# Attention output kept transposed per head, output projection and residual tail rebuilt, and score ring renumbered for the final stretch

A Trainium2 kernel in raw Bass, reviewed for correctness before it was run.

## The reference

~~~python
import numpy as np
import jax
import jax.numpy as jnp
def _softmax(x, axis=-1):
    return jax.nn.softmax(x, axis=axis)
def _gelu(x):
    return jax.nn.gelu(x, approximate=True)
def _silu(x):
    return jax.nn.silu(x)
def _sigmoid(x):
    return jax.nn.sigmoid(x)
def _layernorm(x, axis=-1, eps=1e-05):
    m = jnp.mean(x, axis=axis, keepdims=True)
    v = jnp.var(x, axis=axis, keepdims=True)
    return (x - m) / jnp.sqrt(v + eps)
def _scatter_add(tgt, idx, src, axis=0):
    return tgt.at[idx].add(src)
def _segment_sum(src, seg, n):
    return jax.ops.segment_sum(src, seg, n)
kernel_name = 'mk_prb_d1_jaxref_r4_e43d69'
def setup_inputs(seed: int=0):
    np.random.seed(seed)
    _w = jnp.asarray
    def _L0_attn_setup():
        import jax, jax.numpy as jnp
        import numpy as np
        import math
        D_MODEL = 256
        NUM_HEADS = 16
        D_HEAD = D_MODEL // NUM_HEADS
        N_FREQ = D_HEAD // 2 + 1
        COMPRESSION_RATIO = 0.5
        def _spectral_filter(t, mask):
            tf = jnp.fft.rfft(t, axis=-1)
            tf = tf * mask
            return jnp.fft.irfft(tf, n=t.shape[-1], axis=-1).astype(t.dtype)
        key = jax.random.key(seed)
        k_x, k_qkv, k_out, k_b, k_m = jax.random.split(key, 5)
        B, S = (2, 512)
        x = jax.random.normal(k_x, (B, S, D_MODEL), dtype=jnp.float32)
        w_qkv = jax.random.normal(k_qkv, (D_MODEL, 3 * D_MODEL), dtype=jnp.float32) / math.sqrt(D_MODEL)
        w_out = jax.random.normal(k_out, (D_MODEL, D_MODEL), dtype=jnp.float32) / math.sqrt(D_MODEL)
        b_out = jax.random.normal(k_b, (D_MODEL,), dtype=jnp.float32) * 0.01
        init_logit = math.log(COMPRESSION_RATIO / (1.0 - COMPRESSION_RATIO))
        mask_logits = init_logit + 0.1 * jax.random.normal(k_m, (N_FREQ,), dtype=jnp.float32)
        return {'x': x, 'w_qkv': w_qkv, 'w_out': w_out, 'b_out': b_out, 'mask_logits': mask_logits}
    _L0_attn_in = _L0_attn_setup()
    def _L0_ffn_setup():
        import jax, jax.numpy as jnp
        import numpy as np
        import math
        BETA = 0.9
        THRESHOLD = 1.0
        NUM_STEPS = 5
        ALPHA = 2.0
        @jax.custom_vjp
        def spike_fn(u):
            return (u > 0).astype(u.dtype)
        def _spike_fwd(u):
            return (spike_fn(u), u)
        def _spike_bwd(u, g):
            s = jnp.pi / 2.0 * ALPHA * u
            return (g * (ALPHA / 2.0) / (1.0 + s * s),)
        spike_fn.defvjp(_spike_fwd, _spike_bwd)
        key = jax.random.key(seed)
        k1, k2, k3 = jax.random.split(key, 3)
        n_embd = 256
        x = jax.random.normal(k1, (4, 512, n_embd), dtype=jnp.float32)
        W_fc = jax.random.normal(k2, (4 * n_embd, n_embd), dtype=jnp.float32) / math.sqrt(n_embd)
        W_proj = jax.random.normal(k3, (n_embd, 4 * n_embd), dtype=jnp.float32) / math.sqrt(4 * n_embd)
        return {'x': x, 'W_fc': W_fc, 'W_proj': W_proj}
    _L0_ffn_in = _L0_ffn_setup()
    _d = {'L0_attn_x': _L0_attn_in['x'], 'L0_attn_w_qkv': _L0_attn_in['w_qkv'], 'L0_attn_w_out': _L0_attn_in['w_out'], 'L0_attn_b_out': _L0_attn_in['b_out'], 'L0_attn_mask_logits': _L0_attn_in['mask_logits'], 'L0_ffn_W_fc': _L0_ffn_in['W_fc'], 'L0_ffn_W_proj': _L0_ffn_in['W_proj']}
    _x0 = _d['L0_attn_x']
    _d['L0_attn_x'] = jax.random.normal(jax.random.fold_in(jax.random.key(seed), 1), (2, 2048, 256), dtype=_x0.dtype)
    del _x0
    return _d
def reference(L0_attn_x, L0_attn_w_qkv, L0_attn_w_out, L0_attn_b_out, L0_attn_mask_logits, L0_ffn_W_fc, L0_ffn_W_proj):
    def _L0_attn_ref(x, w_qkv, w_out, b_out, mask_logits):
        import jax, jax.numpy as jnp
        import numpy as np
        import math
        D_MODEL = 256
        NUM_HEADS = 16
        D_HEAD = D_MODEL // NUM_HEADS
        N_FREQ = D_HEAD // 2 + 1
        COMPRESSION_RATIO = 0.5
        def _spectral_filter(t, mask):
            tf = jnp.fft.rfft(t, axis=-1)
            tf = tf * mask
            return jnp.fft.irfft(tf, n=t.shape[-1], axis=-1).astype(t.dtype)
        B, S, D = x.shape
        H, dh = (NUM_HEADS, D_HEAD)
        qkv = x @ w_qkv
        q, k, v = jnp.split(qkv, 3, axis=-1)
        to_heads = lambda t: t.reshape(B, S, H, dh).transpose(0, 2, 1, 3)
        q, k, v = (to_heads(q), to_heads(k), to_heads(v))
        mask = jax.nn.sigmoid(mask_logits)
        q = _spectral_filter(q, mask)
        k = _spectral_filter(k, mask)
        scores = jnp.einsum('bhqd,bhkd->bhqk', q, k) / math.sqrt(dh)
        attn = jax.nn.softmax(scores, axis=-1)
        out = jnp.einsum('bhqk,bhkd->bhqd', attn, v)
        out = out.transpose(0, 2, 1, 3).reshape(B, S, D)
        return out @ w_out + b_out
    def _L0_ffn_ref(x, W_fc, W_proj):
        import jax, jax.numpy as jnp
        import numpy as np
        import math
        BETA = 0.9
        THRESHOLD = 1.0
        NUM_STEPS = 5
        ALPHA = 2.0
        @jax.custom_vjp
        def spike_fn(u):
            return (u > 0).astype(u.dtype)
        def _spike_fwd(u):
            return (spike_fn(u), u)
        def _spike_bwd(u, g):
            s = jnp.pi / 2.0 * ALPHA * u
            return (g * (ALPHA / 2.0) / (1.0 + s * s),)
        spike_fn.defvjp(_spike_fwd, _spike_bwd)
        h = jnp.square(jax.nn.relu(jnp.einsum('bsd,fd->bsf', x, W_fc)))
        y = jnp.einsum('bsf,df->bsd', h, W_proj)
        def step(mem, _):
            reset = jax.lax.stop_gradient(spike_fn(mem - THRESHOLD))
            mem_new = BETA * mem + y - reset * THRESHOLD
            spk = spike_fn(mem_new - THRESHOLD)
            return (mem_new, spk)
        mem0 = jnp.zeros_like(y)
        _, spks = jax.lax.scan(step, mem0, None, length=NUM_STEPS)
        return jnp.sum(spks, axis=0) / NUM_STEPS
    x = L0_attn_x
    xn = _layernorm(x, axis=-1)
    x = x + _L0_attn_ref(xn, L0_attn_w_qkv, L0_attn_w_out, L0_attn_b_out, L0_attn_mask_logits) + _L0_ffn_ref(xn, L0_ffn_W_fc, L0_ffn_W_proj)
    return x
_drawn_inputs = setup_inputs
def setup_inputs(seed=0):
    import zlib
    import numpy as np
    out = dict(_drawn_inputs(seed))
    spreads = {}
    factors = {'L0_attn_b_out': 7.009, 'L0_attn_mask_logits': 35.705}
    for name, (base, spread) in spreads.items():
        noise = np.random.default_rng([zlib.crc32(name.encode()), seed]).standard_normal(out[name].shape)
        drawn = base * np.exp(spread * noise) if base else spread * noise
        out[name] = jnp.asarray(drawn.astype(out[name].dtype))
    for name, factor in factors.items():
        out[name] = (out[name] * factor).astype(out[name].dtype)
    return out
~~~

## The kernel before

This version passed the check below.

Parts that the change does not touch are left out, as marked.

~~~python
from contextlib import ExitStack
import numpy as np
import concourse.bass as bass
from concourse import mybir
P = 128
B, S, D = 2, 2048, 256
H, DH = 16, 16
F = 4 * D
NF = DH // 2 + 1
TOK = B * S
KC = D // P
NT = TOK // P
TB = S // P
BLK = 512
NB = TOK // BLK
KT = BLK // P
QB = 2 * H * DH // P
FC = F // P
HALF = S // 2
ROWS = 4 * DH + 2
UNITS = 2 * TB
STEPS = 2 * TB
LEAD = 8
FIRST_MAX = 2 * (UNITS - LEAD)
LAG = 2
FIRST = 6
PS = 4
QK_BANKS = 2
AHEAD = [0, 4, 8, 8]
USES = 3
STACK = 6 * 16
SIDE = 4 * DH
SPIKES = 5
BETA = 0.9
EPS = 1e-5
SCALE = float(DH) ** -0.5
# ... lines 37 to 39 left out
ALU = mybir.AluOpType
ACT = mybir.ActivationFunctionType
AX = mybir.AxisListType.X
def build(nc, x, wqk, wv, wout, bout, logits, wfc, wproj, basis, eye, out):
    with ExitStack() as ctx:
        def sb(name, shape, dt=F32):
            return ctx.enter_context(nc.sbuf_tensor(name, shape, dt))
        def sem(name):
            return ctx.enter_context(nc.semaphore(name))
        qk_dram = nc.dram_tensor("qk_scratch", [2, H, 2, DH, TOK], F32, kind="Internal").ap()
        zero_dram = nc.dram_tensor("zero_scratch", [2, S], F32, kind="Internal").ap()
        xnT = sb("xnT", [P, KC, TOK])
        v_all = sb("v_all", [P, NT, D])
        attn = sb("attn", [P, NT, D])
        counts = sb("counts", [P, NT, D], BF16)
        qst = [sb(f"qst{i}", [ROWS, S], F32R) for i in range(2)]
        kst = [sb(f"kst{i}", [ROWS, S], F32R) for i in range(2)]
        qup = sb("qup", [P, S], F32R)
        kup = [sb(f"kup{i}", [P, HALF], F32R) for i in range(2)]
        probs = sb("probs", [P, PS, HALF])
# ... lines 60 to 64 left out
        ident = sb("ident", [P, P])
        relu_sb = sb("relu_sb", [P, FC, P])
        hid_sb = sb("hid_sb", [P, FC, P])
        y_sb = sb("y_sb", [P, D])
        lif = sb("lif", [P, 7, D])
        o_sb = sb("o_sb", [P, 2, TB // 2, 32])
        pmax = sb("pmax", [P, TB, 4])
        nmax = sb("nmax", [P, 8])
        shift = sb("shift", [P, 32])
        shiftT = sb("shiftT", [P, 32])
        rden = sb("rden", [P, TB // 2])
        stats = sb("stats", [P, KT, 6])
        meanvar = sb("meanvar", [P, KT, 2])
        rstd = sb("rstd", [P, 5, KT])
        carrier = sb("carrier", [P, 2])
        filt = sb("filt", [P, 3, NF])
        x_in = attn[:, 0:2 * KT, :].rearrange("p (b k) d -> p b k d", b=2)
        x_norm = attn[:, 2 * KT:4 * KT, :].rearrange("p (b k) d -> p b k d", b=2)
        xb = probs[:, 0:2, :].rearrange("p b (c t) -> p b c t", c=KC)
        hilo = [t.rearrange("p (c t) -> p c t", c=2) for t in
                (probs[:, 2, :], probs[:, 3, :], relu_sb[:, :, :].rearrange("p f t -> p (f t)"),
                 hid_sb[:, :, :].rearrange("p f t -> p (f t)"))]
        early = counts[:, :, :].bitcast(F32).rearrange("p a b -> p (a b)")
        basis_sb = early[:, 0:NF * P].rearrange("p (f e) -> p f e", f=NF)
# ... lines 89 to 92 left out
        at += KC * QB * P
        wv_sb = early[:, at:at + KC * D].rearrange("p (c e) -> p c e", c=KC)
        at += KC * D
        filter_sb = early[:, at:at + P]
        assert at + 2 * P <= NT * D // 2
        filter_acc = [filter_sb, early[:, at + P:at + 2 * P]]
        x_end = [t[:, :, :].rearrange("p f t -> p (f t)").rearrange("p (k d) -> p k d", k=KT)
                 for t in (relu_sb, hid_sb)]
        attn_end = v_all[:, 0:2 * KT, :].rearrange("p (b k) d -> p b k d", b=2)
        attnT_end = v_all[:, 2 * KT:4 * KT, :].rearrange("p (b k) d -> p b (k d)", b=2)
        out_end = v_all[:, 4 * KT:6 * KT, :].rearrange("p (b k) d -> p b k d", b=2)
        ring = ctx.enter_context(nc.psum_tensor("ring", [P, 3, HALF], F32))
        banks = ctx.enter_context(nc.psum_tensor("banks", [P, 2, BLK], F32))
        po, misc = banks[:, 0, :], banks[:, 1, :]
        even_slot, max_slot, odd_slot = (ring[:, k, :] for k in range(3))
        end_slot = [even_slot, odd_slot]
        def score_slot(g):
            return ring[:, (4 * (g // 2) + g % 2) % 3, :]
        def unit_slot(g):
            return ring[:, (4 * (g // 2) + 2 + g % 2) % 3, :]
        mx = max_slot.rearrange("p (c e) -> p c e", c=2)
        proj_end = [max_slot.rearrange("p (k d) -> p k d", k=KT),
                    banks[:, :, :].rearrange("p b (c d) -> p (b c) d", c=2)]
        ident_in = sem("ident_in")
        logits_in = sem("logits_in")
        const_in = sem("const_in")
        late_in = sem("late_in")
        preset = sem("preset")
        zero_out = sem("zero_out")
# ... lines 122 to 156 left out
        misc_taken = sem("misc_taken")
        den_ready = sem("den_ready")
        normalised = sem("normalised")
        squared = sem("squared")
        lif_step = sem("lif_step")
        lif_done = sem("lif_done")
        end_x = [sem(f"end_x{i}") for i in range(2)]
        end_staged = sem("end_staged")
        end_spikes = sem("end_spikes")
        end_tr = sem("end_tr")
        end_trT = sem("end_trT")
        end_proj = sem("end_proj")
        end_base = sem("end_base")
        end_sum = sem("end_sum")
        end_out = [sem(f"end_out{i}") for i in range(2)]
        x_blocks = x.rearrange("b (n k p) d -> (b n) p k d", k=KT, p=P)
        out_blocks = out.rearrange("b (n k p) d -> (b n) p k d", k=KT, p=P)
        def use(i, k):
            return USES * i + 2 + k
        DOWN, UP_A, UP_B = range(USES)
        def qk_psum(w):
# ... lines 178 to 180 left out
        def _(sp):
            def load_x(t, p):
                sp.dma_start(x_in[:, p], x_blocks[t]).then_inc(x_landed[p], 16)
            load_x(0, 0)
            sp.dma_start(filt[:, 0, :], logits.partition_broadcast(P)).then_inc(logits_in, 16)
            sp.dma_start(ident[:], eye).then_inc(ident_in, 16)
            sp.dma_start(basis_sb, basis).then_inc(const_in, 16)
            sp.dma_start(wqk_raw, wqk).then_inc(const_in, 16)
# ... lines 189 to 195 left out
            def store_block(t):
                for w in range(QB):
                    g = w % 2
                    sp.wait_ge(lo_done, QB * t + w + 1 + QK_BANKS)
                    for part in range(2):
                        dst = qk_dram[w // 2, g * 8:(g + 1) * 8, part, :, bass.ds(t * BLK, BLK)]
                        sp.dma_start(dst, hilo[w][:, part, :]).then_inc(stored[w], 16)
            def load_stack(h, b):
                tok = slice(b * S, (b + 1) * S)
                for part in range(2):
                    for dup in range(2):
                        r = (2 * part + dup) * DH
                        sp.dma_start(qst[b][r:r + DH, :].bitcast(F32), qk_dram[0, h, part, :, tok]).then_inc(stack_in[b], 16)
                for dup in range(2):
                    r = dup * 2 * DH
                    src = qk_dram[1, h, :, :, tok].rearrange("r d t -> (r d) t")
                    sp.dma_start(kst[b][r:r + 2 * DH, :].bitcast(F32), src).then_inc(stack_in[b], 16)
            def load_upper_keys(h, b):
                for dup in range(2):
                    r = SIDE + dup * 2 * DH
                    src = qk_dram[1, h, :, :, b * S:(b + 1) * S].rearrange("r d (u c e) -> (r d) u c e", u=2, c=2)
                    sp.dma_start(kup[b][r:r + 2 * DH, :].rearrange("p (u e) -> p u e", u=2).bitcast(F32),
                                 src[:, :, 1, :]).then_inc(kup_in[b], 16)
            def load_upper_queries(h, b, half):
                cols = slice(half * HALF, (half + 1) * HALF)
                for part in range(2):
                    for dup in range(2):
                        r = SIDE + (2 * part + dup) * DH
                        src = qk_dram[0, h, part, :, b * S + half * HALF:b * S + (half + 1) * HALF]
                        sp.dma_start(qup[r:r + DH, cols].bitcast(F32), src).then_inc(qup_in[half], 16)
            def store_shift(n, b, half):
                sp.wait_ge(shift_turned, n + 1)
                cols = slice(half * HALF, (half + 1) * HALF)
                dst = qst[b][4 * DH:ROWS, cols].rearrange("r (t j q) -> r t j q", j=4, q=32)
                for j in range(4):
                    sp.dma_start(dst[:, :, j, :].bitcast(F32), shiftT[32 * j:32 * j + 16, :]).then_inc(shift_in, 16)
            def next_x(t, p):
                sp.wait_ge(ln_done, t + 1)
                load_x(t + 2, p)
            with sp.Fori(0, NB // 4) as n:
                for p in range(2):
                    next_x(2 * n + p, p)
                    store_block(2 * n + p)
            for t in range(NB // 2, NB):
# ... lines 240 to 250 left out
                if t == NB // 2:
                    sp.dma_start(wfc_sb[:], wfc.rearrange("(c p) e -> p c e", p=P)).then_inc(late_in, 16)
                if t == NB // 2 + 1:
                    sp.dma_start(wproj_sb[:], wproj.rearrange("(c p) e -> p c e", p=P)).then_inc(late_in, 16)
                if t == NB // 2 + 2:
                    sp.dma_start(wout_sb[:], wout.rearrange("(c p) e -> p c e", p=P)).then_inc(late_in, 16)
                    sp.dma_start(bout_sb[:], bout.partition_broadcast(P)).then_inc(late_in, 16)
            store_shift(0, 0, 0)
            for w in range(QB):
                sp.wait_ge(stored[w], 32 * (NB + 1))
            def head(h, b, last=False):
                i = 2 * h + b
                if not last:
                    sp.wait_ge(exp_done, STEPS * i + 2)
                    load_stack(h + b, 1 - b)
                    load_upper_keys(h + b, 1 - b)
                    load_upper_queries(h + b, 1 - b, 0)
                store_shift(2 * i + 1, b, 1)
                if not last:
                    sp.wait_ge(mx_ready, FIRST_MAX + STEPS * i + LEAD)
                    load_upper_queries(h + b, 1 - b, 1)
                    store_shift(2 * i + 2, 1 - b, 0)
            for h in range(H - 1):
                for b in range(B):
                    head(h, b)
            head(H - 1, 0)
            head(H - 1, 1, last=True)
            def end_load(t, p):
                sp.dma_start(x_end[p], x_blocks[t]).then_inc(end_x[p], 16)
            sp.wait_ge(misc_full, use(NT - 1, DOWN) + 1)
            end_load(0, 0)
            end_load(1, 1)
            def end_store(t, p):
                sp.wait_ge(end_sum, t + 3)
                sp.dma_start(out_blocks[t], out_end[:, p]).then_inc(end_out[p], 16)
            with sp.Fori(0, NB // 2 - 1) as n:
                for p in range(2):
                    t = 2 * n + p
                    sp.wait_ge(end_spikes, t + 1)
                    end_load(t + 2, p)
                    end_store(t, p)
            for t in range(NB - 2, NB):
                end_store(t, t % 2)
            for p in range(2):
                sp.wait_ge(end_out[p], 16 * (NB // 2 + 1))
        @block.gpsimd
        def _(pool):
            pool.memset(probs[0:1, 3, :], 0.0).then_inc(preset, 1)
            pool.wait_ge(preset, 1)
            pool.memset(lif[:, 4, :], 0.0).then_inc(preset, 1)
            for i in range(2):
# ... lines 302 to 309 left out
            pool.sem_inc(lo_done, QK_BANKS)
            pool.sem_inc(mx_taken, 2)
            pool.sem_inc(exp_done, 2)
            pool.sem_inc(pv_done, PS)
            for w in range(QB):
                pool.sem_inc(stored[w], 32)
            for s in range(2):
                pool.sem_inc(end_out[s], 16)
            pool.sem_inc(squared, 2)
            for free in (v_taken, lif_done):
                pool.sem_inc(free, 1)
            for free in (end_tr, end_trT, end_proj, end_sum):
                pool.sem_inc(free, 2)
            with pool.Fori(0, NB // 2) as n:
                for p in range(2):
                    t = 2 * n + p
                    pool.wait_ge(xb_ready, t + 1)
                    pool.tensor_copy(xnT[:, :, bass.ds(t * BLK, BLK)], xb[:, p]).then_inc(xnt_copied, 1)
            def stage_v(h, b, after):
                pool.wait_ge(pv_done, after)
                pool.tensor_copy(vst[b][:, :, 0:DH],
                                 v_all[:, b * TB:(b + 1) * TB, bass.ds(h * DH, DH)]).then_inc(vst_ready, 1)
            pool.wait_ge(v_taken, NB + 1)
            stage_v(0, 0, PS)
            mem, decayed, upd, acc, zeros, *spks = (lif[:, k, :] for k in range(7))
            LIF_LINKS = 4 * (SPIKES - 1) + 2
            def square(tile, part, k):
                c = slice(part * FC // 2, (part + 1) * FC // 2)
                pool.wait_ge(misc_taken, use(tile - 1, k) + 1)
                pool.tensor_tensor(hid_sb[:, c], relu_sb[:, c], relu_sb[:, c], ALU.mult).then_inc(squared, 1)
            square(0, 0, UP_A)
            def head(h, b, last=False):
# ... lines 342 to 345 left out
                n = LIF_LINKS * i
                pool.wait_ge(misc_taken, use(i, DOWN) + 1)
                pool.tensor_tensor(acc, zeros, zeros, ALU.add)
                pool.tensor_scalar(spks[0], y_sb[:], 1.0, None, ALU.is_gt)
                pool.tensor_scalar(decayed, y_sb[:], BETA, None, ALU.mult).then_inc(lif_step, 1)
                for step in range(1, SPIKES):
                    pool.wait_ge(lif_step, n + 1)
                    pool.tensor_tensor(upd, decayed, y_sb[:], ALU.add).then_inc(lif_step, 1)
                    pool.wait_ge(lif_step, n + 2)
                    pool.tensor_tensor(mem, upd, spks[(step + 1) % 2], ALU.subtract).then_inc(lif_step, 1)
                    pool.wait_ge(lif_step, n + 3)
                    pool.tensor_tensor(acc, acc, spks[(step + 1) % 2], ALU.add).then_inc(lif_step, 1)
                    pool.tensor_scalar(spks[step % 2], mem, 1.0, None, ALU.is_gt)
                    pool.tensor_scalar(decayed, mem, BETA, None, ALU.mult).then_inc(lif_step, 1)
                    n += 4
                pool.wait_ge(lif_step, n + 1)
                pool.tensor_tensor(acc, acc, spks[(SPIKES - 1) % 2], ALU.add).then_inc(lif_step, 1)
                pool.wait_ge(lif_step, n + 2)
                pool.tensor_tensor(carrier[:, 1:2], zeros[:, 0:1], zeros[:, 0:1], ALU.add)
# ... lines 365 to 373 left out
        def _(act):
# ... lines 375 to 413 left out
            def exponentials(g, s):
                act.wait_ge(score_ready, g + 1)
                act.wait_ge(pv_done, g + 1)
                act.activation(probs[:, s % PS, :], score_slot(g), ACT.Exp, scale=SCALE).then_inc(exp_done, 1)
            def take_up(tile, part, k):
                act.wait_ge(misc_full, use(tile - 1, k) + 1)
                act.wait_ge(squared, 2 * tile + part + 1)
                act.activation(relu_sb[:, part * FC // 2:(part + 1) * FC // 2, :],
                               misc.rearrange("p (f t) -> p f t", f=FC // 2), ACT.Relu).then_inc(misc_taken, 1)
            def head(h, b, last=False):
                i = 2 * h + b
                for s in range(FIRST, STEPS + FIRST):
                    if s == 10:
                        take_up(i, 1, UP_B)
                    if s == 26:
                        act.wait_ge(misc_full, use(i, DOWN) + 1)
                        act.wait_ge(lif_done, i + 1)
                        act.activation(y_sb[:], misc[:, 0:D], ACT.Copy).then_inc(misc_taken, 1)
                    if s == 34 and not last:
                        take_up(i + 1, 0, UP_A)
# ... lines 434 to 441 left out
                exponentials(s, s)
            for h in range(H - 1):
                for b in range(B):
                    head(h, b)
            head(H - 1, 0)
            head(H - 1, 1, last=True)
            with act.Fori(0, NB // 2) as n:
                for p in range(2):
                    t = 2 * n + p
                    act.wait_ge(end_tr, t + 3)
                    act.wait_ge(end_proj, t + 1)
                    act.activation(attnT_end[:, p], end_slot[p], ACT.Copy).then_inc(end_trT, 1)
        @block.tensor
        def _(pe):
            def transpose_block(t, p):
                pe.wait_ge(ln_done, t + 1)
                for c in range(KC):
                    for k in range(KT):
                        mm = pe.transpose(even_slot[:, c * BLK + k * P:c * BLK + (k + 1) * P],
                                          x_norm[:, p, k, c * P:(c + 1) * P], ident[:])
                mm.then_inc(tr_done, 1)
            def fold_filter():
                pe.wait_ge(const_in, 48)
                pe.wait_ge(filt_dve, NF + 2)
                for w in range(QB):
                    for c in range(KC):
                        mm = pe.matmul(odd_slot[:, c * BLK + w * P:c * BLK + (w + 1) * P],
                                       wqk_raw[:, w, c * P:(c + 1) * P], filter_acc[(NF - 1) % 2],
                                       start=True, stop=True)
                mm.then_inc(fold_done, 1)
            def first_max(n):
                tile, chunk, c = n // 4, n % 4, n % 2
                pe.wait_ge(mx_taken, n + 1)
                pe.matmul(mx[:, c, :], qst[0][:, tile * P:(tile + 1) * P], kst[0][:, chunk * BLK:(chunk + 1) * BLK],
                          start=True, stop=True).then_inc(mx_ready, 1)
            def project_qk(t, p, n=None):
                pe.wait_ge(xb_ready, t + 1)
                for w in range(QB):
                    pe.wait_ge(lo_done, QB * t + w + 1)
                    for c in range(KC):
                        mm = pe.matmul(qk_psum(w), wqk_sb[:, c, w * P:(w + 1) * P], xb[:, p, c, :],
                                       start=(c == 0), stop=(c == KC - 1))
                        if c == KC - 1:
                            mm.then_inc(qk_ready, 1)
                        if n is not None:
                            first_max(n + 2 * w + c)
# ... lines 488 to 522 left out
            def maxima(g, unit, b):
# ... lines 524 to 527 left out
                pe.matmul(slot[:, BLK:2 * BLK], qup[SIDE:2 * SIDE, toks], kup[b][SIDE:2 * SIDE, part * BLK:(part + 1) * BLK],
                          start=True, stop=True).then_inc(mx_ready, 1)
            def scores(g, s, b):
                half, kt = s // TB, s % TB
                for c in range(2):
                    q = half * HALF + c * BLK
                    mm = pe.matmul(score_slot(g)[:, c * BLK:(c + 1) * BLK], kst[b][:, kt * P:(kt + 1) * P],
                                   qst[b][:, q:q + BLK], start=True, stop=True)
                mm.then_inc(score_ready, 1)
            def times_v(g, s, b):
                half, kt = s // TB, s % TB
                quarters = probs[:, s % PS, :].rearrange("p (t j q) -> p j t q", j=4, q=32)
                pe.wait_ge(exp_done, g + 1 + 2)
                for j in range(4):
                    mm = pe.matmul(po[32 * j:32 * (j + 1), half * D:(half + 1) * D], vst[b][:, kt, :],
                                   quarters[:, j], start=(kt == 0), stop=(kt == TB - 1))
                mm.then_inc(pv_done, 1)
            def taken(g):
                return FIRST_MAX + 2 + g + 1
            def pair(h, b, s, last=False, beside=lambda: None):
# ... lines 548 to 558 left out
                    pe.wait_ge(qup_in[1], 64 * (i + 2))
                if scored:
                    if s % STEPS == 0:
                        pe.wait_ge(shift_in, 64 * (2 * i + (3 if s else 1)))
                    if s == TB:
                        pe.wait_ge(shift_in, 64 * (2 * i + 2))
                    if g >= 2:
                        pe.wait_ge(exp_done, g + 2)
                    scores(g, s % STEPS, sb_)
                    if g == 0:
                        pe.wait_ge(mx_taken, FIRST_MAX + 2)
                    elif s <= LEAD or not last:
                        pe.wait_ge(mx_taken, taken(g - 2))
                    elif s == LEAD + 2:
                        pe.wait_ge(mx_taken, taken(g - 3))
                    scores(g + 1, (s + 1) % STEPS, sb_)
                beside()
                if ahead:
                    if g == 0:
                        pe.wait_ge(kup_in[0], 32)
                        pe.wait_ge(qup_in[1], 64)
                    else:
                        pe.wait_ge(mx_taken, taken(g - 1))
                    maxima(g, (s - LEAD) % UNITS, mb)
                if ahead:
                    pe.wait_ge(exp_done, g + 3)
                    maxima(g + 1, (s + 1 - LEAD) % UNITS, mb)
                for v in (s - LAG, s - LAG + 1):
                    if v >= 0 and (v < STEPS or not last):
                        if v % TB == 0:
                            pe.wait_ge(po_taken, 2 * i + v // TB)
                            pe.wait_ge(vst_ready, i + 1 + v // STEPS)
                        times_v(STEPS * i + v, v % STEPS, b if v < STEPS else 1 - b)
            def up(tile, f):
# ... lines 593 to 599 left out
            def head(h, b, last=False):
                i = 2 * h + b
                def beside(s):
                    if s == 6:
                        up(i, 6)
                    if s == 8:
                        up(i, 7).then_inc(misc_full, 1)
                    if s == 10:
                        pe.wait_ge(misc_taken, use(i, DOWN))
                        pe.wait_ge(squared, 2 * i + 3)
                        down(0)
# ... lines 611 to 621 left out
                    if s == 26:
                        pe.wait_ge(misc_taken, use(i, UP_A))
                        up(i + 1, 0)
                    if s in (28, 30):
                        up(i + 1, (s - 26) // 2)
                    if s == 32:
                        up(i + 1, 3).then_inc(misc_full, 1)
                    if s == 34:
                        pe.wait_ge(misc_taken, use(i, UP_B))
                        up(i + 1, 4)
                    if s == 36:
# ... lines 633 to 637 left out
            pe.wait_ge(v_taken, NB + 1)
            pe.wait_ge(late_in, 64)
            pe.wait_ge(xnt_copied, NB + 2)
            def first_up(s):
# ... lines 642 to 645 left out
                if s == 2:
                    up(0, 2)
                    up(0, 3).then_inc(misc_full, 1)
                if s == 4:
                    pe.wait_ge(misc_taken, use(-1, UP_B))
                    up(0, 4)
                    up(0, 5)
            for s in range(0, FIRST, 2):
                pair(0, 0, s, beside=lambda: first_up(s))
            for h in range(H - 1):
                for b in range(B):
                    head(h, b)
            head(H - 1, 0)
            head(H - 1, 1, last=True)
            def end_transpose(t, p):
                pe.wait_ge(end_staged, t + 1)
                pe.wait_ge(end_trT, t + 1)
                for c in range(KC):
                    for k in range(KT):
                        mm = pe.transpose(end_slot[p][:, c * BLK + k * P:c * BLK + (k + 1) * P],
                                          attn_end[:, p, k, c * P:(c + 1) * P], ident[:])
                mm.then_inc(end_tr, 1)
            def end_project(t, p):
                pe.wait_ge(end_trT, t + 3)
                pe.wait_ge(end_sum, t + 1)
                for k in range(KT):
                    for c in range(KC):
                        mm = pe.matmul(proj_end[p][:, k, :],
                                       attnT_end[:, p, c * BLK + k * P:c * BLK + (k + 1) * P], wout_sb[:, c, :],
                                       start=(c == 0), stop=(c == KC - 1))
                mm.then_inc(end_proj, 1)
            end_transpose(0, 0)
            with pe.Fori(0, NB // 2 - 1) as n:
                for p in range(2):
                    t = 2 * n + p
                    end_transpose(t + 1, 1 - p)
                    end_project(t, p)
            end_transpose(NB - 1, 1)
            end_project(NB - 2, 0)
            end_project(NB - 1, 1)
        @block.vector
        def _(dve):
            LN_LINKS = 7
            def normalise(t, n, p):
                base = LN_LINKS * t
                dve.wait_ge(x_landed[p], 16 * (n + 1))
# ... lines 692 to 699 left out
                dve.wait_ge(ln_step, base + 2)
                dve.tensor_scalar(rstd[:, 0, :], meanvar[:, :, 1], EPS, None, ALU.add).then_inc(var_ready, 1)
                dve.wait_ge(std_ready, t + 1)
                dve.reciprocal(rstd[:, 2, :], rstd[:, 1, :]).then_inc(ln_step, 1)
                dve.wait_ge(ln_step, base + 3)
                dve.tensor_tensor(rstd[:, 3, :], rstd[:, 2, :], rstd[:, 2, :], ALU.mult).then_inc(ln_step, 1)
                dve.wait_ge(ln_step, base + 4)
                dve.tensor_tensor(rstd[:, 4, :], rstd[:, 3, :], rstd[:, 0, :], ALU.mult).then_inc(ln_step, 1)
                dve.wait_ge(ln_step, base + 5)
                dve.tensor_scalar(rstd[:, 3, :], rstd[:, 4, :], -0.5, 1.5, ALU.mult, ALU.add).then_inc(ln_step, 1)
                dve.wait_ge(ln_step, base + 6)
                dve.tensor_tensor(rstd[:, 4, :], rstd[:, 3, :], rstd[:, 2, :], ALU.mult).then_inc(ln_step, 1)
                dve.wait_ge(ln_step, base + 7)
                dve.wait_ge(tr_done, t + 1)
# ... lines 714 to 717 left out
            def build_filter():
                dve.wait_ge(filt_act, 1)
                dve.tensor_scalar(filt[:, 2, :], filt[:, 1, :], 1.0, None, ALU.add).then_inc(filt_dve, 1)
                dve.wait_ge(filt_dve, 1)
                dve.reciprocal(filt[:, 0, :], filt[:, 2, :]).then_inc(filt_dve, 1)
                dve.wait_ge(filt_dve, 2)
                dve.wait_ge(const_in, 48)
                for f in range(NF):
# ... lines 726 to 728 left out
                    else:
                        dve.wait_ge(filt_dve, f + 2)
                        dve.scalar_tensor_tensor(out=to, in0=basis_sb[:, f, :], scalar=gate, in1=filter_acc[1 - f % 2],
                                                 op0=ALU.mult, op1=ALU.add).then_inc(filt_dve, 1)
            def first_max(n):
                tile, chunk = n // 4, n % 4
                dve.wait_ge(mx_ready, n + 1)
                dve.tensor_reduce(pmax[:, tile, chunk:chunk + 1], mx[:, n % 2, :], AX, ALU.max).then_inc(mx_taken, 1)
            def unit_max(g, s):
                unit = (s - LEAD) % UNITS
                tile, first = unit // 2, 2 * (unit % 2)
                dve.wait_ge(mx_ready, FIRST_MAX + g + 1)
                dve.tensor_reduce(pmax[:, tile, first:first + 2],
                                  unit_slot(g).rearrange("p (c e) -> p c e", c=2), AX, ALU.max).then_inc(mx_taken, 1)
            def low_parts(t, n=None):
                for w in range(QB):
# ... lines 745 to 748 left out
                    dve.tensor_tensor(hilo[w][:, 1, :].bitcast(F32R), qk_psum(w), hilo[w][:, 0, :],
                                      ALU.subtract).then_inc(lo_done, 1)
            def split_shift(link, n, half, chunks=None):
                if link == 0:
                    dve.wait_ge(mx_taken, chunks + 2)
                    dve.tensor_reduce(nmax[:], pmax[:, half * 8:half * 8 + 8, :], AX, ALU.max,
                                      negate=True).then_inc(max_step, 1)
# ... lines 756 to 763 left out
                    dve.wait_ge(shift_split, n + 1)
                    if n:
                        dve.wait_ge(shift_in, 64 * n)
                    else:
                        dve.wait_ge(shift_blank, 1)
                    dve.transpose(shiftT[:], shift[:]).then_inc(shift_turned, 1)
            dve.memset(shift[:, 16:32], 0.0).then_inc(shift_blank, 1)
            normalise(0, 0, 0)
            build_filter()
            normalise(1, 0, 1)
            with dve.Fori(0, NB // 4) as n:
                for p in range(2):
                    t = 2 * n + p
# ... lines 777 to 791 left out
            for n in range(chunk, 2 * (UNITS - LEAD)):
                first_max(n)
            def take_output(h, b, half):
                n = 2 * (2 * h + b) + half
                dve.wait_ge(pv_done, (n + 1) * TB + PS)
                dve.transpose(o_sb[:, half, :, :].rearrange("p t e -> p (t e)"),
                              po[:, half * D:(half + 1) * D]).then_inc(po_taken, 1)
            def normalise_output(h, b, half):
                n = 2 * (2 * h + b) + half
                dve.wait_ge(po_taken, n + 1)
                dve.reciprocal(rden[:], o_sb[:, half, :, DH]).then_inc(den_ready, 1)
                dve.wait_ge(den_ready, n + 1)
                first = b * TB + half * (TB // 2)
                dve.tensor_tensor(attn[:, first:first + TB // 2, bass.ds(h * DH, DH)], o_sb[:, half, :, 0:DH],
                                  rden[:, :].rearrange("p (t a) -> p t a", a=1).broadcast_to([P, TB // 2, DH]),
                                  ALU.mult).then_inc(normalised, 1)
            for s in range(FIRST):
                unit_max(s, s)
            def head(h, b, last=False):
                i = 2 * h + b
                for s in range(FIRST, STEPS + FIRST):
                    g = STEPS * i + s
                    if s == TB + LAG:
# ... lines 815 to 817 left out
                    for half, start in ((1, LEAD), (0, LEAD + TB)):
                        if s == start and (half or not last):
                            for link in range(4):
                                split_shift(link, 2 * i + 2 - half, half, FIRST_MAX + g)
                    if s < LEAD or not last:
                        unit_max(g, s)
                    if s == TB + LAG:
                        normalise_output(h, b, 0)
                    if s == STEPS + LAG:
                        normalise_output(h, b, 1)
            for h in range(H - 1):
                for b in range(B):
                    head(h, b)
            head(H - 1, 0)
            head(H - 1, 1, last=True)
            def end_stage(t, p):
                dve.wait_ge(end_tr, t + 1)
                dve.tensor_copy(attn_end[:, p], attn[:, bass.ds(t * KT, KT), :]).then_inc(end_staged, 1)
            def end_base_of(t, n, p):
                dve.wait_ge(end_x[p], 16 * (n + 1))
                dve.wait_ge(end_out[p], 16 * n + 16)
                dve.scalar_tensor_tensor(out=out_end[:, p], in0=counts[:, bass.ds(t * KT, KT), :],
                                         scalar=1.0 / SPIKES, in1=x_end[p],
                                         op0=ALU.mult, op1=ALU.add).then_inc(end_spikes, 1)
                dve.wait_ge(end_spikes, t + 1)
                dve.tensor_tensor(out_end[:, p], out_end[:, p],
                                  bout_sb[:, :].rearrange("p (k d) -> p k d", k=1).broadcast_to([P, KT, D]),
                                  ALU.add).then_inc(end_base, 1)
            def end_add(t, p):
                dve.wait_ge(end_base, t + 1)
                dve.wait_ge(end_proj, t + 3)
                dve.tensor_tensor(out_end[:, p], proj_end[p], out_end[:, p], ALU.add).then_inc(end_sum, 1)
            dve.wait_ge(normalised, 2 * NT)
            dve.wait_ge(pv_done, STEPS * NT + PS)
            end_stage(0, 0)
            end_stage(1, 1)
            dve.wait_ge(late_in, 64)
            dve.wait_ge(lif_done, NT)
            with dve.Fori(0, NB // 2 - 1) as n:
                for p in range(2):
                    t = 2 * n + p
                    end_base_of(t, n, p)
                    end_stage(t + 2, p)
                    end_add(t, p)
            end_base_of(NB - 2, NB // 2 - 1, 0)
            end_add(NB - 2, 0)
            dve.wait_ge(lif_done, NT + 1)
            end_base_of(NB - 1, NB // 2 - 1, 1)
            end_add(NB - 1, 1)
def filter_basis():
    e = np.arange(DH)
    one = np.zeros((NF, DH, DH))
    for f in range(NF):
        weight = 1.0 if f in (0, DH // 2) else 2.0
        one[f] = weight / DH * np.cos(2 * np.pi * f * (e[:, None] - e[None, :]) / DH)
# ... lines 873 to 876 left out
def kernel(L0_attn_x, L0_attn_w_qkv, L0_attn_w_out, L0_attn_b_out, L0_attn_mask_logits, L0_ffn_W_fc, L0_ffn_W_proj):
# ... lines 878 to 895 left out
    args = {
        name: nc.dram_tensor(name, a.shape, mybir.dt.from_np(a.dtype), kind="ExternalInput").ap()
        for name, a in arrays.items()
    }
    out = nc.dram_tensor("out", (B, S, D), F32, kind="ExternalOutput").ap()
# ... lines 901 to 904 left out
~~~

## The change

Each head's normalised output is turned back to feature-major by a second 32x32 block transpose and moved by DMA straight into `attnT`. The tail therefore needs no PE transposes, no staging copies and no ScalarE evacuations. The residual input is loaded early into the dead `xnT` buffer, and the bias and the first two blocks' spike counts are added there during the last head. The output projection rotates over the three ring slots. Once no more maxima units exist, scores use the ring alone, three deep.

~~~diff
--- before.py
+++ after.py
@@ -21,8 +21,9 @@
 UNITS = 2 * TB
 STEPS = 2 * TB
 LEAD = 8
 FIRST_MAX = 2 * (UNITS - LEAD)
+ALONE = STEPS * (B * H - 1) + LEAD
 LAG = 2
 FIRST = 6
 PS = 4
 QK_BANKS = 2
@@ -49,9 +50,9 @@
         qk_dram = nc.dram_tensor("qk_scratch", [2, H, 2, DH, TOK], F32, kind="Internal").ap()
         zero_dram = nc.dram_tensor("zero_scratch", [2, S], F32, kind="Internal").ap()
         xnT = sb("xnT", [P, KC, TOK])
         v_all = sb("v_all", [P, NT, D])
-        attn = sb("attn", [P, NT, D])
+        attnT = sb("attnT", [P, KC, TOK])
         counts = sb("counts", [P, NT, D], BF16)
         qst = [sb(f"qst{i}", [ROWS, S], F32R) for i in range(2)]
         kst = [sb(f"kst{i}", [ROWS, S], F32R) for i in range(2)]
         qup = sb("qup", [P, S], F32R)
@@ -67,8 +68,10 @@
         hid_sb = sb("hid_sb", [P, FC, P])
         y_sb = sb("y_sb", [P, D])
         lif = sb("lif", [P, 7, D])
         o_sb = sb("o_sb", [P, 2, TB // 2, 32])
+        o_scaled = sb("o_scaled", [P, TB // 2, 32])
+        o_turned = [sb(f"o_turned{i}", [P, D]) for i in range(2)]
         pmax = sb("pmax", [P, TB, 4])
         nmax = sb("nmax", [P, 8])
         shift = sb("shift", [P, 32])
         shiftT = sb("shiftT", [P, 32])
@@ -77,10 +80,10 @@
         meanvar = sb("meanvar", [P, KT, 2])
         rstd = sb("rstd", [P, 5, KT])
         carrier = sb("carrier", [P, 2])
         filt = sb("filt", [P, 3, NF])
-        x_in = attn[:, 0:2 * KT, :].rearrange("p (b k) d -> p b k d", b=2)
-        x_norm = attn[:, 2 * KT:4 * KT, :].rearrange("p (b k) d -> p b k d", b=2)
+        x_in = attnT[:, 0, 0:2 * KT * D].rearrange("p (b k d) -> p b k d", b=2, k=KT)
+        x_norm = attnT[:, 0, 2 * KT * D:4 * KT * D].rearrange("p (b k d) -> p b k d", b=2, k=KT)
         xb = probs[:, 0:2, :].rearrange("p b (c t) -> p b c t", c=KC)
         hilo = [t.rearrange("p (c t) -> p c t", c=2) for t in
                 (probs[:, 2, :], probs[:, 3, :], relu_sb[:, :, :].rearrange("p f t -> p (f t)"),
                  hid_sb[:, :, :].rearrange("p f t -> p (f t)"))]
@@ -95,25 +98,21 @@
         at += KC * D
         filter_sb = early[:, at:at + P]
         assert at + 2 * P <= NT * D // 2
         filter_acc = [filter_sb, early[:, at + P:at + 2 * P]]
-        x_end = [t[:, :, :].rearrange("p f t -> p (f t)").rearrange("p (k d) -> p k d", k=KT)
-                 for t in (relu_sb, hid_sb)]
-        attn_end = v_all[:, 0:2 * KT, :].rearrange("p (b k) d -> p b k d", b=2)
-        attnT_end = v_all[:, 2 * KT:4 * KT, :].rearrange("p (b k) d -> p b (k d)", b=2)
-        out_end = v_all[:, 4 * KT:6 * KT, :].rearrange("p (b k) d -> p b k d", b=2)
+        ends = [xnT[:, t // 4, (t % 4) * KT * D:(t % 4 + 1) * KT * D].rearrange("p (k d) -> p k d", k=KT) for t in range(NB)]
         ring = ctx.enter_context(nc.psum_tensor("ring", [P, 3, HALF], F32))
         banks = ctx.enter_context(nc.psum_tensor("banks", [P, 2, BLK], F32))
         po, misc = banks[:, 0, :], banks[:, 1, :]
         even_slot, max_slot, odd_slot = (ring[:, k, :] for k in range(3))
-        end_slot = [even_slot, odd_slot]
         def score_slot(g):
+            if g >= ALONE:
+                return ring[:, (2 * ALONE + g - ALONE) % 3, :]
             return ring[:, (4 * (g // 2) + g % 2) % 3, :]
         def unit_slot(g):
             return ring[:, (4 * (g // 2) + 2 + g % 2) % 3, :]
         mx = max_slot.rearrange("p (c e) -> p c e", c=2)
-        proj_end = [max_slot.rearrange("p (k d) -> p k d", k=KT),
-                    banks[:, :, :].rearrange("p b (c d) -> p (b c) d", c=2)]
+        proj_end = [ring[:, k, :].rearrange("p (k d) -> p k d", k=KT) for k in range(3)]
         ident_in = sem("ident_in")
         logits_in = sem("logits_in")
         const_in = sem("const_in")
         late_in = sem("late_in")
@@ -159,17 +158,17 @@
         normalised = sem("normalised")
         squared = sem("squared")
         lif_step = sem("lif_step")
         lif_done = sem("lif_done")
-        end_x = [sem(f"end_x{i}") for i in range(2)]
-        end_staged = sem("end_staged")
-        end_spikes = sem("end_spikes")
-        end_tr = sem("end_tr")
-        end_trT = sem("end_trT")
+        o_blank = sem("o_blank")
+        out_turned = sem("out_turned")
+        out_moved = [[sem(f"out_moved{b}_{half}") for half in range(2)] for b in range(B)]
+        end_x = [sem(f"end_x{i}") for i in range(NB)]
+        end_bias = sem("end_bias")
         end_proj = sem("end_proj")
         end_base = sem("end_base")
         end_sum = sem("end_sum")
-        end_out = [sem(f"end_out{i}") for i in range(2)]
+        end_out = sem("end_out")
         x_blocks = x.rearrange("b (n k p) d -> (b n) p k d", k=KT, p=P)
         out_blocks = out.rearrange("b (n k p) d -> (b n) p k d", k=KT, p=P)
         def use(i, k):
             return USES * i + 2 + k
@@ -228,8 +227,16 @@
                 cols = slice(half * HALF, (half + 1) * HALF)
                 dst = qst[b][4 * DH:ROWS, cols].rearrange("r (t j q) -> r t j q", j=4, q=32)
                 for j in range(4):
                     sp.dma_start(dst[:, :, j, :].bitcast(F32), shiftT[32 * j:32 * j + 16, :]).then_inc(shift_in, 16)
+            def move_output(i, half):
+                n, h, b = 2 * i + half, i // 2, i % 2
+                sp.wait_ge(out_turned, n + 1)
+                row, col = h * DH % P, b * S + half * HALF
+                dst = attnT[row:row + DH, h * DH // P, col:col + HALF].rearrange("e (t j q) -> e t j q", j=4, q=32)
+                for j in range(4):
+                    src = o_turned[half][32 * j:32 * j + DH, :].rearrange("e (t q) -> e t q", q=32)
+                    sp.dma_start(dst[:, :, j, :], src).then_inc(out_moved[b][half], 16)
             def next_x(t, p):
                 sp.wait_ge(ln_done, t + 1)
                 load_x(t + 2, p)
             with sp.Fori(0, NB // 4) as n:
@@ -264,36 +271,31 @@
                     sp.wait_ge(exp_done, STEPS * i + 2)
                     load_stack(h + b, 1 - b)
                     load_upper_keys(h + b, 1 - b)
                     load_upper_queries(h + b, 1 - b, 0)
+                if i:
+                    move_output(i - 1, 1)
                 store_shift(2 * i + 1, b, 1)
                 if not last:
                     sp.wait_ge(mx_ready, FIRST_MAX + STEPS * i + LEAD)
                     load_upper_queries(h + b, 1 - b, 1)
+                else:
+                    sp.wait_ge(misc_full, use(i - 1, UP_B) + 1)
+                    for t in range(NB):
+                        sp.dma_start(ends[t], x_blocks[t]).then_inc(end_x[t], 16)
+                move_output(i, 0)
+                if not last:
                     store_shift(2 * i + 2, 1 - b, 0)
             for h in range(H - 1):
                 for b in range(B):
                     head(h, b)
             head(H - 1, 0)
             head(H - 1, 1, last=True)
-            def end_load(t, p):
-                sp.dma_start(x_end[p], x_blocks[t]).then_inc(end_x[p], 16)
-            sp.wait_ge(misc_full, use(NT - 1, DOWN) + 1)
-            end_load(0, 0)
-            end_load(1, 1)
-            def end_store(t, p):
-                sp.wait_ge(end_sum, t + 3)
-                sp.dma_start(out_blocks[t], out_end[:, p]).then_inc(end_out[p], 16)
-            with sp.Fori(0, NB // 2 - 1) as n:
-                for p in range(2):
-                    t = 2 * n + p
-                    sp.wait_ge(end_spikes, t + 1)
-                    end_load(t + 2, p)
-                    end_store(t, p)
-            for t in range(NB - 2, NB):
-                end_store(t, t % 2)
-            for p in range(2):
-                sp.wait_ge(end_out[p], 16 * (NB // 2 + 1))
+            move_output(B * H - 1, 1)
+            for t in range(NB):
+                sp.wait_ge(end_sum, t + 1)
+                sp.dma_start(out_blocks[t], ends[t]).then_inc(end_out, 16)
+            sp.wait_ge(end_out, 16 * NB)
         @block.gpsimd
         def _(pool):
             pool.memset(probs[0:1, 3, :], 0.0).then_inc(preset, 1)
             pool.wait_ge(preset, 1)
@@ -312,15 +314,11 @@
             pool.sem_inc(exp_done, 2)
             pool.sem_inc(pv_done, PS)
             for w in range(QB):
                 pool.sem_inc(stored[w], 32)
-            for s in range(2):
-                pool.sem_inc(end_out[s], 16)
             pool.sem_inc(squared, 2)
             for free in (v_taken, lif_done):
                 pool.sem_inc(free, 1)
-            for free in (end_tr, end_trT, end_proj, end_sum):
-                pool.sem_inc(free, 2)
             with pool.Fori(0, NB // 2) as n:
                 for p in range(2):
                     t = 2 * n + p
                     pool.wait_ge(xb_ready, t + 1)
@@ -444,14 +442,8 @@
                 for b in range(B):
                     head(h, b)
             head(H - 1, 0)
             head(H - 1, 1, last=True)
-            with act.Fori(0, NB // 2) as n:
-                for p in range(2):
-                    t = 2 * n + p
-                    act.wait_ge(end_tr, t + 3)
-                    act.wait_ge(end_proj, t + 1)
-                    act.activation(attnT_end[:, p], end_slot[p], ACT.Copy).then_inc(end_trT, 1)
         @block.tensor
         def _(pe):
             def transpose_block(t, p):
                 pe.wait_ge(ln_done, t + 1)
@@ -561,18 +553,18 @@
                     if s % STEPS == 0:
                         pe.wait_ge(shift_in, 64 * (2 * i + (3 if s else 1)))
                     if s == TB:
                         pe.wait_ge(shift_in, 64 * (2 * i + 2))
-                    if g >= 2:
-                        pe.wait_ge(exp_done, g + 2)
-                    scores(g, s % STEPS, sb_)
-                    if g == 0:
-                        pe.wait_ge(mx_taken, FIRST_MAX + 2)
-                    elif s <= LEAD or not last:
-                        pe.wait_ge(mx_taken, taken(g - 2))
-                    elif s == LEAD + 2:
-                        pe.wait_ge(mx_taken, taken(g - 3))
-                    scores(g + 1, (s + 1) % STEPS, sb_)
+                    for x in (g, g + 1):
+                        if x == 1:
+                            pe.wait_ge(mx_taken, FIRST_MAX + 2)
+                        elif x >= ALONE + 3:
+                            pe.wait_ge(exp_done, x)
+                        elif x > ALONE or x % 2:
+                            pe.wait_ge(mx_taken, taken(x - 3))
+                        elif x:
+                            pe.wait_ge(exp_done, x + 2)
+                        scores(x, x % STEPS, sb_)
                 beside()
                 if ahead:
                     if g == 0:
                         pe.wait_ge(kup_in[0], 32)
@@ -656,34 +648,18 @@
                 for b in range(B):
                     head(h, b)
             head(H - 1, 0)
             head(H - 1, 1, last=True)
-            def end_transpose(t, p):
-                pe.wait_ge(end_staged, t + 1)
-                pe.wait_ge(end_trT, t + 1)
-                for c in range(KC):
-                    for k in range(KT):
-                        mm = pe.transpose(end_slot[p][:, c * BLK + k * P:c * BLK + (k + 1) * P],
-                                          attn_end[:, p, k, c * P:(c + 1) * P], ident[:])
-                mm.then_inc(end_tr, 1)
-            def end_project(t, p):
-                pe.wait_ge(end_trT, t + 3)
-                pe.wait_ge(end_sum, t + 1)
+            for t in range(NB):
+                pe.wait_ge(out_moved[t * BLK // S][t * BLK % S // HALF], 64 * H)
+                if t >= 3:
+                    pe.wait_ge(end_sum, t - 2)
                 for k in range(KT):
+                    tok = t * BLK + k * P
                     for c in range(KC):
-                        mm = pe.matmul(proj_end[p][:, k, :],
-                                       attnT_end[:, p, c * BLK + k * P:c * BLK + (k + 1) * P], wout_sb[:, c, :],
+                        mm = pe.matmul(proj_end[t % 3][:, k, :], attnT[:, c, tok:tok + P], wout_sb[:, c, :],
                                        start=(c == 0), stop=(c == KC - 1))
                 mm.then_inc(end_proj, 1)
-            end_transpose(0, 0)
-            with pe.Fori(0, NB // 2 - 1) as n:
-                for p in range(2):
-                    t = 2 * n + p
-                    end_transpose(t + 1, 1 - p)
-                    end_project(t, p)
-            end_transpose(NB - 1, 1)
-            end_project(NB - 2, 0)
-            end_project(NB - 1, 1)
         @block.vector
         def _(dve):
             LN_LINKS = 7
             def normalise(t, n, p):
@@ -766,8 +742,9 @@
                         dve.wait_ge(shift_in, 64 * n)
                     else:
                         dve.wait_ge(shift_blank, 1)
                     dve.transpose(shiftT[:], shift[:]).then_inc(shift_turned, 1)
+            dve.memset(o_scaled[:, :, DH:32], 0.0).then_inc(o_blank, 1)
             dve.memset(shift[:, 16:32], 0.0).then_inc(shift_blank, 1)
             normalise(0, 0, 0)
             build_filter()
             normalise(1, 0, 1)
@@ -800,12 +777,27 @@
                 n = 2 * (2 * h + b) + half
                 dve.wait_ge(po_taken, n + 1)
                 dve.reciprocal(rden[:], o_sb[:, half, :, DH]).then_inc(den_ready, 1)
                 dve.wait_ge(den_ready, n + 1)
-                first = b * TB + half * (TB // 2)
-                dve.tensor_tensor(attn[:, first:first + TB // 2, bass.ds(h * DH, DH)], o_sb[:, half, :, 0:DH],
+                dve.tensor_tensor(o_scaled[:, :, 0:DH], o_sb[:, half, :, 0:DH],
                                   rden[:, :].rearrange("p (t a) -> p t a", a=1).broadcast_to([P, TB // 2, DH]),
                                   ALU.mult).then_inc(normalised, 1)
+                dve.wait_ge(normalised, n + 1)
+                if n >= 2:
+                    past = n // 2 - 1
+                    dve.wait_ge(out_moved[past % 2][half], 64 * (past // 2 + 1))
+                else:
+                    dve.wait_ge(o_blank, 1)
+                dve.transpose(o_turned[half][:], o_scaled[:, :, :].rearrange("p t e -> p (t e)")).then_inc(out_turned, 1)
+            def end_bias_of(t):
+                dve.wait_ge(end_x[t], 16)
+                dve.tensor_tensor(ends[t], ends[t], bout_sb[:, :].rearrange("p (k d) -> p k d", k=1).broadcast_to([P, KT, D]),
+                                  ALU.add).then_inc(end_bias, 1)
+            def end_base_of(t):
+                dve.wait_ge(end_bias, t + 1)
+                dve.wait_ge(lif_done, min(4 * t + 5, NT + 1))
+                dve.scalar_tensor_tensor(out=ends[t], in0=counts[:, t * KT:(t + 1) * KT, :], scalar=1.0 / SPIKES,
+                                         in1=ends[t], op0=ALU.mult, op1=ALU.add).then_inc(end_base, 1)
             for s in range(FIRST):
                 unit_max(s, s)
             def head(h, b, last=False):
                 i = 2 * h + b
@@ -820,51 +812,29 @@
                             for link in range(4):
                                 split_shift(link, 2 * i + 2 - half, half, FIRST_MAX + g)
                     if s < LEAD or not last:
                         unit_max(g, s)
-                    if s == TB + LAG:
+                    if s == TB + LAG + 1:
                         normalise_output(h, b, 0)
-                    if s == STEPS + LAG:
+                    if last and s == TB + LAG + 1:
+                        dve.wait_ge(late_in, 64)
+                        for t in range(NB):
+                            end_bias_of(t)
+                        for t in range(2):
+                            end_base_of(t)
+                    if s == STEPS + LAG + 1:
                         normalise_output(h, b, 1)
             for h in range(H - 1):
                 for b in range(B):
                     head(h, b)
             head(H - 1, 0)
             head(H - 1, 1, last=True)
-            def end_stage(t, p):
-                dve.wait_ge(end_tr, t + 1)
-                dve.tensor_copy(attn_end[:, p], attn[:, bass.ds(t * KT, KT), :]).then_inc(end_staged, 1)
-            def end_base_of(t, n, p):
-                dve.wait_ge(end_x[p], 16 * (n + 1))
-                dve.wait_ge(end_out[p], 16 * n + 16)
-                dve.scalar_tensor_tensor(out=out_end[:, p], in0=counts[:, bass.ds(t * KT, KT), :],
-                                         scalar=1.0 / SPIKES, in1=x_end[p],
-                                         op0=ALU.mult, op1=ALU.add).then_inc(end_spikes, 1)
-                dve.wait_ge(end_spikes, t + 1)
-                dve.tensor_tensor(out_end[:, p], out_end[:, p],
-                                  bout_sb[:, :].rearrange("p (k d) -> p k d", k=1).broadcast_to([P, KT, D]),
-                                  ALU.add).then_inc(end_base, 1)
-            def end_add(t, p):
+            for t in range(NB):
+                if t + 2 < NB:
+                    end_base_of(t + 2)
                 dve.wait_ge(end_base, t + 1)
-                dve.wait_ge(end_proj, t + 3)
-                dve.tensor_tensor(out_end[:, p], proj_end[p], out_end[:, p], ALU.add).then_inc(end_sum, 1)
-            dve.wait_ge(normalised, 2 * NT)
-            dve.wait_ge(pv_done, STEPS * NT + PS)
-            end_stage(0, 0)
-            end_stage(1, 1)
-            dve.wait_ge(late_in, 64)
-            dve.wait_ge(lif_done, NT)
-            with dve.Fori(0, NB // 2 - 1) as n:
-                for p in range(2):
-                    t = 2 * n + p
-                    end_base_of(t, n, p)
-                    end_stage(t + 2, p)
-                    end_add(t, p)
-            end_base_of(NB - 2, NB // 2 - 1, 0)
-            end_add(NB - 2, 0)
-            dve.wait_ge(lif_done, NT + 1)
-            end_base_of(NB - 1, NB // 2 - 1, 1)
-            end_add(NB - 1, 1)
+                dve.wait_ge(end_proj, t + 1)
+                dve.tensor_tensor(ends[t], proj_end[t % 3], ends[t], ALU.add).then_inc(end_sum, 1)
 def filter_basis():
     e = np.arange(DH)
     one = np.zeros((NF, DH, DH))
     for f in range(NF):
~~~

## The check

The check is the build for the chip, then a run in the instruction-level simulator with its race detector on. The run must end, and the outputs must be finite and agree with the reference within bounds. The ways it can end:

A. it passes
B. a data race: two accesses to the same memory (SBUF, PSUM or DRAM) that nothing orders, a PSUM bank conflict among them
C. a semaphore race: a wait that different increments can meet, or an increment or clear that is not ordered with a wait and can change what the wait sees
D. deadlock or hang: instructions wait on each other for ever, whether the build finds the cycle, the simulator stops, or the run times out
E. NaN or inf turns up in an output or on the way
F. wrong values: finite, but they differ from the reference by more than the check allows
G. a read of memory that was never written or still holds another tile's data, or an access out of bounds
H. the build refuses the kernel: no space, an operand or instruction that the hardware rules do not allow, or a check of the builder such as low-precision accumulation
I. the chip stops the program with an error

## The review, before the run

**Score ring past `ALONE`.** `ALONE` = 32·31+8 = 1000. The last maxima unit is g = 999, since `unit_max` runs only for `s < LEAD` in the last head.
- As positions in the three-slot ring, unit 998 is 1998, unit 999 is 1999, and score x from 1000 on is x+1000. The old and new formulas meet without a gap.
- Each position must wait for the user three places back. `exp_done` starts at 2, so exp g leaves g+3.
- x = 1000 follows score 999 and waits `exp_done` 1002. x = 1001 follows unit 998 and waits `taken(998)`. x = 1002 follows unit 999 and waits `taken(999)`. x ≥ 1003 follows score x-3 and waits `exp_done, x`. All are exact.
- Earlier x keep the old waits: even x+2, odd `taken(x-3)`, and x = 1 the 50 of `FIRST_MAX + 2`.
- Running three scores ahead adds no cycle. exp x-3 needs `times_v` x-7, which PE has already issued.

**`o_scaled` and `o_turned`.**
- Columns 16..31 of `o_scaled` are memset once, guarded by `o_blank`. The transpose waits `normalised, n + 1`.
- The next overwrite of `o_scaled` comes after a wait on a later VectorE reciprocal. `rden` and `o_sb` already relied on that kind of ordering.
- `o_turned[half]` is reused one head later, after `out_moved[past % 2][half]` reaches 64·(past//2+1). That is the four DMAs of head i-1. The next increments on that semaphore can only follow that wait, so no other increments can meet it.

**Layout.** `o_sb[32j+q, t, e]` turns into `o_turned[32j+e, 32t+q]`. The move writes column t·128+32j+q and row h·16+e, split as row mod 128 and chunk. This matches `wout_sb` as `(c p) e`. All 256 features × 4096 tokens get written.

**`attnT` over `x_in`/`x_norm`.** The first move follows `out_turned`. VectorE reaches that only after every layer-norm read, and after PE results that follow all PE transposes.

**`xnT` reused as `ends`.**
- The last readers are `up(31, 6)` and `up(31, 7)`. SP waits for `use(30, UP_B) + 1` = 95.
- Tiles 0..30 give 93 increments, tile 31's first half 94, and `up(31, 7)` is exactly 95.
- Eight blocks of 1024 columns fill the buffer without overlap, each with its own `end_x`.

**Deadlock on SP.** Head i first issues the stack loads, then waits for VectorE's s = 35 of head i-1, s = 8, s = 19 and s = 24, in VectorE's own order.
- `normalise_output` at s = 19 or 35 needs moves issued in an earlier SP position.
- The second-half query load precedes `move_output(i, 0)`, so PE's unit 16 is not held.
- In the last head, VectorE's bias adds at s = 19 need loads gated only on PE's s = 8 and on the shift store from VectorE's s = 8. Both are already past.

**Tail counts.**
- `lif_done` starts at 1, so block t needs 4t+5; t = 7 gives 33 = `NT + 1`.
- `end_bias`, `end_base`, `end_proj` and `end_sum` have no presets and are waited at t+1.
- PE reuses `proj_end[t % 3]` at `end_sum` t-2, which is the sum of t-3. `end_out` is 8·16.
- PE waits `out_moved` 64·16 for the right batch and half.
- The ring is free, because `times_v(1023)` waited for `exp_done` 1026.

**PSUM.** Each projection group is 256 fp32 and stays within one bank. A second group in that bank starts only after the first is complete. VectorE reads one slot while PE writes another. The final add has one PSUM input, as the Trainium skill's PSUM page requires.

**Space.** The new tiles add 3 KiB per partition. Assuming fp32 for the declarations not shown, the total goes from about 218.4 to 221.4 KiB. The Trainium skill's SBUF page gives 224 KiB active and about 208 after descriptor scratch. On that estimate the earlier version already exceeded 208 KiB and built, so scratch is probably not reserved in full.

**Numerics.** Only the order of the residual additions changes.

**Least trust.** The SBUF budget, because the limit set in the unshown build lines cannot be read. After it comes the ring handover at 1000..1003, which works out.

A 87%, B 4%, C 1%, D 2%, E 0.5%, F 2%, G 0.5%, H 3%, I 0%.

Forecast: A

## The result

The version passed the check. It also gave the right result on a Trainium2 chip.

## Why

The version passed the race-detected simulator run and was right on a trn2 chip. The broken variants below are worked out by hand and marked "not run".

**Score ring.** `ALONE` is 32·31+8 = 1000. Counted as positions before `% 3`, scores 998 and 999 sit at 1996 and 1997, units 998 and 999 at 1998 and 1999, and score 1000 at 2000. The old and new formulas of `score_slot` therefore meet without a gap, and each position must wait for the user three back. `exp_done` starts at 2, so exponential g leaves g+3.
- Score 1000 follows score 999 and waits `exp_done` 1002.
- Scores 1001 and 1002 follow units 998 and 999 and wait `taken(x - 3)`.
- From 1003 on, `pe.wait_ge(exp_done, x)` means exponential x-3.

Keeping the old formula past 1000 would put scores 1003 and 1004 at 2005 and 2008, which are the same slot. The wait for exponential 1001 would then let 1004 overwrite 1003 before it was read (not run).

**`o_turned`.** Both batches share one tile per half. Before the transpose VectorE runs `dve.wait_ge(out_moved[past % 2][half], 64 * (past // 2 + 1))`. That asks for all four DMAs of the preceding head, which lie on the other batch's semaphore. Indexing it by the current batch with the same count would have made head 1 wait on `out_moved[1][0]` for 64, which only its own move can raise, and that move waits for this transpose: a deadlock (not run).

**`o_scaled`.** The transpose waits `normalised, n + 1` for its input. The unused columns come from the memset behind `o_blank`. Without that memset the transpose would read bytes never written, although the move never copies the resulting rows (not run). The next overwrite is ordered by VectorE's own sequence, through the wait on `den_ready` from a later reciprocal.

**Layout.** `o_sb[32j+q, t, e]` becomes `o_turned[32j+e, 32t+q]`. The move writes row `h * DH % P` plus e, chunk `h * DH // P`, token t·128+32j+q. `wout_sb` uses the same split of features.

**`xnT` as `ends`.** SP waits `use(i - 1, UP_B) + 1`, which is 95 for i = 31. Tile i's three uses of `misc` end at 3i+1, 3i+2 and 3i+3, so 95 is tile 31's second half, incremented on `up(i, 7)`. Matmuls finish in order, so no reader of `xnT` remains. A threshold one lower would let the loads overwrite data that tile 31's second half still needs (not run).

**Queue order on SP.** Within a head SP waits for `out_turned` of the earlier head's second half, then the odd shift, `out_turned` of the first half, and the even shift. VectorE produces them in that order, at s = 35 of the earlier head and s = 8, 19 and 24. At the end `move_output(B * H - 1, 1)` stands before the store loop. Had it stood after, the cycle would be: SP at store 6 waits for `end_sum` 7, VectorE for `end_proj` 7, and PE for `out_moved[1][1]` at 1024, which only that move completes (not run).

**Tail.** `proj_end[t % 3]` is reused after `end_sum` t-2, the sum of block t-3. The first three uses are free because `times_v` for step 1023 waited for `exp_done` 1026. `lif_done` starts at 1, so block t needs 4t+5, and 33 for the last.

**Not settled.** The run shows no separate cause for any one line. The free SBUF margin is not printed; the build shows only that the 3 KiB of new tiles fit.

## On a chip

The simulator pass alone leaves open whether real timing breaks an ordering; the Trainium skill's "VectorE: DVE Perf Modes" page says a same-engine dependence is not safe by sequence alone for a read after a write, and here every such read in the new code has a wait, and the rewrite of `o_scaled` follows the wait on `den_ready` from a later reciprocal. The chip run reported here was right, though one result does not cover every timing.

## The review in hindsight

The forecast of A was right. The deciding step was turning the two slot formulas into one list of positions and matching each wait to the user three places back: "The old and new formulas meet without a gap". The second was counting `misc_full` to 95 before allowing the loads into `xnT`, and the third was laying SP's waits beside VectorE's order.

The weaker step is the space estimate, "from about 218.4 to 221.4 KiB", which rests on declarations that are left out. The review marked it as an assumption and as the place of least trust, and the build settled it. The change in size, 3 KiB, was countable and correct: `attnT` is as large as `attn`, and only `o_scaled` and the two `o_turned` tiles are new.

For the `o_scaled` overwrite the review named the wait on a later reciprocal, which is the real ordering, and added that `rden` and `o_sb` "already relied on that kind of ordering". The addition is an argument by analogy, though it held.

## What to carry to other kernels

When a ring of slots changes its numbering partway, write the users of both formulas as one sequence of positions and check that every wait names the user one ring length back, above all at the handover. When a dead buffer is given a new life, count the semaphore to the exact last reader. When waits are added to an in-order queue, lay them beside the producer's program order, and confirm that nothing queued behind a wait is needed to satisfy it.
